# A change to a kernel

A Trainium2 kernel in raw Bass. Each change is traced through the code before it is run; then its result is given, and at the end why.

## The inputs

From the reference program:

~~~python
kernel_name = 'mk_prb_d4_jaxref_r8_775e81'
~~~

The reference program's inputs, by name, type and shape:

~~~text
L0_attn_inputs: float32 [16, 256, 128]
L0_attn_W_in: float32 [128, 512]
L0_attn_K_conv: float32 [4, 1, 256]
L0_attn_b_conv: float32 [256]
L0_attn_W_x: float32 [128, 96]
L0_attn_W_dt: float32 [64, 256]
L0_attn_b_dt: float32 [256]
L0_attn_A_log: float32 [256, 16]
L0_attn_D: float32 [256]
L0_attn_W_out: float32 [256, 128]
L0_attn_b_out: float32 [128]
L0_ffn_norm_weight: float32 [128]
L0_ffn_router_weight: float32 [16, 128]
L0_ffn_router_bias: float32 [16]
L0_ffn_fc1_weight: float32 [12, 512, 128]
L0_ffn_fc1_bias: float32 [12, 512]
L0_ffn_fc2_weight: float32 [12, 128, 512]
L0_ffn_fc2_bias: float32 [12, 128]
L0_ffn_constant_vectors: float32 [2, 128]
L1_attn_Wq: float32 [128, 128]
L1_attn_bq: float32 [128]
L1_attn_Wk: float32 [128, 128]
L1_attn_bk: float32 [128]
L1_attn_Wv: float32 [128, 128]
L1_attn_bv: float32 [128]
L1_attn_Wo: float32 [128, 128]
L1_attn_bo: float32 [128]
L1_ffn_w1: float32 [8, 352, 128]
L1_ffn_w2: float32 [8, 128, 352]
L1_ffn_w3: float32 [8, 352, 128]
L1_ffn_new_w1: float32 [1, 352, 128]
L1_ffn_new_w2: float32 [1, 128, 352]
L1_ffn_new_w3: float32 [1, 352, 128]
L1_ffn_gate_weight: float32 [8, 128]
L1_ffn_new_gate_weight: float32 [1, 128]
L1_ffn_gate_bias: float32 [1]
L2_attn_w_qkv: float32 [128, 384]
L2_attn_b_qkv: float32 [384]
L2_attn_a_q: float32 [8, 16]
L2_attn_b_q: float32 [16, 8]
L2_attn_a_v: float32 [8, 16]
L2_attn_b_v: float32 [16, 8]
L2_attn_w_proj: float32 [128, 128]
L2_attn_b_proj: float32 [128]
L2_ffn_ln_g: float32 [128]
L2_ffn_ln_b: float32 [128]
L2_ffn_attn_w: float32 [128, 128]
L2_ffn_attn_b: float32 [128]
L2_ffn_gate_w: float32 [128, 8]
L2_ffn_w1: float32 [8, 128, 512]
L2_ffn_b1: float32 [8, 512]
L2_ffn_w2: float32 [8, 512, 128]
L2_ffn_b2: float32 [8, 128]
L2_ffn_next_w: float32 [128, 128]
L2_ffn_next_b: float32 [128]
L3_attn_ln_g: float32 [128]
L3_attn_ln_b: float32 [128]
L3_attn_W_in: float32 [128, 640]
L3_attn_b_in: float32 [640]
L3_attn_W_out: float32 [256, 128]
L3_attn_b_out: float32 [128]
L3_attn_gamma_q: float32 [128]
L3_attn_beta_q: float32 [128]
L3_attn_gamma_k: float32 [128]
L3_attn_beta_k: float32 [128]
L3_ffn_wg: float32 [128, 8]
L3_ffn_w1: float32 [8, 128, 512]
L3_ffn_b1: float32 [8, 512]
L3_ffn_w2: float32 [8, 512, 128]
L3_ffn_b2: float32 [8, 128]
~~~

## The kernel

This version passes the check below. Parts that the changes do not touch are left out, as marked.

~~~python
from collections import namedtuple
from contextlib import ExitStack, contextmanager
import concourse.bass as bass
from concourse import mybir
F32 = mybir.dt.float32
BF16 = mybir.dt.bfloat16
I32 = mybir.dt.int32
ALU = mybir.AluOpType
ACT = mybir.ActivationFunctionType
AX_X = mybir.AxisListType.X
P = 128
D = 128
BATCH, T = 16, 256
N = BATCH * T
NT = N // P
QT = T // P
# ... lines 17 to 21 left out
EXP_CENTRE = 2e-6
DI, DS, DTR, TAPS = 256, 16, 64, 4
DC = DI // P
# ... lines 25 to 35 left out
    def __init__(self, eng, sem, base=0):
        self.eng, self.sem, self.base, self.n = eng, sem, base, 0
    def add(self, ins):
        self.n += 1
        ins.then_inc(self.sem, 1)
    def wait(self):
        self.eng.wait_ge(self.sem, self.base + self.n)
    def step(self, ins):
        self.add(ins)
        self.wait()
@contextmanager
def section(nc, title, *names):
    sems = [nc.alloc_semaphore(f"{title}_{n}") for n in names]
    with ExitStack() as ctx:
        def sb(name, shape, dt=F32):
            return ctx.enter_context(nc.sbuf_tensor(f"{title}_{name}", shape, dt))
        yield namedtuple("Section", names + ("sems", "sb"))(*sems, sems, sb)
    nc.clear_and_free_semaphores(sems)
    nc.all_engine_barrier()
def rows(ap):
    return ap.rearrange("p a b -> p (a b)")
# ... lines 57 to 59 left out
        def _(sp):
            sp.dma_start(g.x[:], t["x"].rearrange("(t p) d -> p t d", p=P)).then_inc(s.x_in, 16)
            sp.wait_ge(s.x_in, 16)
# ... lines 63 to 82 left out
def normalise(nc, g, title, src, dst, dst_t, kind, scale_col=None, bias_col=None, w_row=None):
    G = 4
    with section(nc, title, "cols_in", "stats_done", "aggr_done", "var_ready", "std_ready", "rstd_step", "xn_ready",
# ... lines 86 to 94 left out
        with nc.Block() as block:
            @block.sync
            def _(sp):
                nonlocal n_cols
                for c, col in enumerate((scale_col, bias_col)):
                    if col is not None:
                        sp.dma_start(cols[:, c:c + 1], col).then_inc(s.cols_in, 16)
                        n_cols += 16
                if w_row is not None:
                    sp.dma_start(wr[:], w_row.to_broadcast([P, D])).then_inc(s.cols_in, 16)
                    n_cols += 16
# ... lines 106 to 138 left out
            def _(pe):
                for i in range(NT):
                    pe.wait_ge(s.xn_ready, i + 1)
                    ins = nc.tensor.transpose(g.ps[:, i // G, (i % G) * P:(i % G + 1) * P], dst[:, i, :], g.ident[:])
                    if i % G == G - 1:
                        ins.then_inc(s.turned, 1)
            @block.scalar
            def _(act):
# ... lines 147 to 150 left out
                for b in range(NT // G):
                    act.wait_ge(s.turned, b + 1)
                    to = dst_t[:, b * G * P:(b + 1) * G * P]
                    if scale_col is not None:
                        nc.scalar.activation(to, g.ps[:, b, :], ACT.Identity, scale=cols[:, 0:1],
                                             bias=cols[:, 1:2]).then_inc(s.t_ready, 1)
                    else:
                        nc.scalar.copy(to, g.ps[:, b, :]).then_inc(s.t_ready, 1)
                act.wait_ge(s.t_ready, NT // G)
def mamba_in(nc, g, t, u, gate):
    XZ = 8
    with section(nc, "conv", "w_in", "xz_ready", "conv_step", "act_done") as s:
# ... lines 163 to 166 left out
        with nc.Block() as block:
            @block.sync
            def _(sp):
                for dst, src in ((w, "m_w_in"), (taps, "m_taps"), (bc, "m_b_conv")):
                    sp.dma_start(dst[:], t[src]).then_inc(s.w_in, 16)
# ... lines 172 to 188 left out
            def _(dve):
                dve.wait_ge(s.w_in, 48)
                dve.sem_inc(s.conv_step, 2 * XZ)
                def body(b, p):
# ... lines 193 to 195 left out
                    for k, shift in ((1, 0), (0, -1), (2, 1), (3, 2)):
# ... lines 197 to 207 left out
                        if shift != 2:
                            step.wait()
# ... lines 210 to 212 left out
            def _(act):
                act.wait_ge(s.w_in, 48)
                nc.scalar.preload_act_table(ACT.Silu)
                act.sem_inc(s.act_done, 2)
                def body(b, p):
                    act.wait_ge(s.xz_ready, b + 1)
                    nc.scalar.activation(gate[:, :, bass.ds(b * T, T)],
                                         g.ps[:, 2 * p + 1, :].rearrange("p (c t) -> p c t", c=DC), ACT.Silu)
                    act.wait_ge(s.conv_step, b * XZ + 3 * XZ)
                    for c in range(DC):
                        ins = nc.scalar.activation(u[:, c, bass.ds(b * T, T)], acc[:, p, c, :], ACT.Silu,
# ... lines 224 to 266 stand in the diff
                pool.wait_ge(s.sel_fill, 1)
                for q in range(3):
                    v = sel[2 * DS * q:2 * DS * (q + 1), :, :]
                    nc.gpsimd.affine_select(out=v, in_=v, compare_op=ALU.not_equal, fill=1.0, base=0,
# ... lines 271 to 407 stand in the diff
    with section(nc, title, "w_in", "zeroed", "iota_done", "logits_ready", "step", "shift_ready", "exp_ready",
                 "chosen_ready", "pos_ready", "rows_ready", "scattered") as s:
        W = s.sb("router", [P, E])
        bias = s.sb("bias", [P, E])
        rev = s.sb("rev", [P, E])
        lg = s.sb("lg", [P, NT, E])
        p = s.sb("p", [P, NT, E])
# ... lines 415 to 441 left out
        with nc.Block() as block:
            @block.sync
            def _(sp):
                sp.dma_start(W[:], t[router]).then_inc(s.w_in, 16)
                if title == "route0":
                    sp.dma_start(bias[:], t["f0_router_b"].to_broadcast([P, E])).then_inc(s.w_in, 16)
                if title == "route1":
                    sp.dma_start(bias[:], t["f1_gate_b"].to_broadcast([P, E])).then_inc(s.w_in, 16)
                rep = n_rows * D // P // 512
                sp.dma_start(disp.rearrange("(p r) d -> p (r d)", p=P).rearrange("p (r c) -> p r c", c=512),
                             g.zeros[:, None, :].to_broadcast([P, rep, 512])).then_inc(s.zeroed, 16)
            n_w = 32 if title in ("route0", "route1") else 16
            @block.tensor
            def _(pe):
# ... lines 456 to 461 left out
                ch = chosen[:].rearrange("p t e -> p (t e)")
                nc.tensor.matmul(g.ps[:, 1, 0:NT * E], g.before[:], ch, start=True, stop=True)
                nc.tensor.matmul(g.ps[:, 2, 0:NT * E], g.ones_b[:], ch, start=True, stop=True).then_inc(s.pos_ready, 1)
            @block.scalar
            def _(act):
                if title == "route0":
# ... lines 468 to 470 left out
                    nc.scalar.activation(val[:, 1, :], sm[:], ACT.Sigmoid, scale=-1.0).then_inc(s.exp_ready, 1)
# ... lines 472 to 476 left out
            def _(dve):
# ... lines 478 to 483 left out
                c.wait()
# ... lines 485 to 494 left out
                if title != "route0":
                    dve.sem_inc(s.shift_ready, 1)
# ... lines 497 to 590 left out
def experts(nc, g, t, title, packed, n_exp, cap, disp, ybuf, func):
    CT, HC = cap // P, cap // 2
    W2, B1, B2, WN = FC * P, 2 * FC * P, 2 * FC * P + FC, 2 * FC * P + FC + D
    H = 2 * FC
# ... lines 595 to 601 left out
        w_in, x_in, stored = (s.w_in0, s.w_in1), (s.x_in0, s.x_in1), (s.stored0, s.stored1)
        y_ps = g.ps[:, 6:8, :].rearrange("p k c -> p (k c)")[:, 0:CT * D].rearrange("p (t d) -> p t d", d=D)
        t_ps = g.ps[:, 4:6, :].rearrange("p k c -> p (k c)")[:, 0:cap]
        def each(eng, body):
            with eng.Fori(0, n_exp // 2 - 1) as it:
                for p in range(2):
                    body(it * 2 + p, it, p, False)
            body(n_exp - 2, n_exp // 2 - 1, 0, False)
            body(n_exp - 1, n_exp // 2 - 1, 1, True)
        with nc.Block() as block:
            @block.sync
            def _(sp):
                def body(e, it, p, last):
                    sp.wait_ge(s.turned, e + 1)
                    sp.dma_start(xin[:, p], disp[bass.ds(e * cap, cap), :].rearrange("(t p) d -> p t d", p=P)
                                 ).then_inc(x_in[p], 16)
                    sp.wait_ge(s.y_out, e + 1)
                    sp.dma_start(w[:, p], t[packed][bass.ds(e, 1)].rearrange("a p n -> (a p) n")).then_inc(w_in[p], 16)
                each(sp, body)
# ... lines 621 to 677 left out
            def _(pool):
                def body(e, it, p, last):
                    pool.wait_ge(s.y_out, e + 3)
                    pool.dma_start(ybuf[bass.ds(e * cap, cap), :].rearrange("(t p) d -> p t d", p=P),
                                   yo[:, p]).then_inc(stored[p], 16)
                each(pool, body)
                for p in range(2):
                    pool.wait_ge(stored[p], n_exp // 2 * 16)
# ... lines 686 to 694 left out
            def _(sp):
                if xr is not None:
                    sp.dma_start(cv[:], t["f0_const"].to_broadcast([P, 2, D])).then_inc(s.cv_in, 16)
            @block.gpsimd
            def _(pool):
                for i in range(NT):
                    for k in range(top):
                        pool.indirect_dma_start(gb[:, k, i, :], None, ybuf,
                                                bass.IndirectOffsetOnAxis(ap=r.rows_i[:, k, i:i + 1], axis=0),
                                                bounds_check=ybuf.shape[0] - 1,
                                                oob_is_err=False).then_inc(gathered[i // GRP], 16)
# ... lines 706 to 725 left out
def grouped(nc, g, t, disp, ybuf, r):
    NJ = TILES1
    with section(nc, "grouped", "w_in", "x_in0", "x_in1", "turned", "xt_ready", "ab_ready", "a_ready", "h_ready",
# ... lines 729 to 738 left out
        def each(eng, body):
            with eng.Fori(0, NJ // 2 - 1) as it:
                for p in range(2):
                    body(it * 2 + p, it, p, False)
            body(NJ - 2, NJ // 2 - 1, 0, False)
            body(NJ - 1, NJ // 2 - 1, 1, True)
        with nc.Block() as block:
            @block.sync
            def _(sp):
                sp.dma_start(w13[:], t["f1_w13"]).then_inc(s.w_in, 16)
                sp.dma_start(w2[:], t["f1_w2"]).then_inc(s.w_in, 16)
                def body(j, it, p, last):
                    sp.wait_ge(s.turned, j + 1)
                    sp.dma_start(xin[:, p, :], disp[bass.ds(j * P, P), :]).then_inc(x_in[p], 16)
                each(sp, body)
            @block.tensor
            def _(pe):
# ... lines 756 to 771 left out
                def body(j, it, p, last):
# ... lines 773 to 788 left out
                    ins.then_inc(s.y_ready, 1)
# ... lines 790 to 793 left out
            def _(act):
                nc.scalar.preload_act_table(ACT.Silu)
                act.sem_inc(s.ht_ready, 2)
                def body(j, it, p, last):
# ... lines 798 to 804 left out
                    nc.scalar.copy(ht[0:n, p, 2, :], g.ps[0:n, 4 * p + 3, 2 * P:3 * P]).then_inc(s.ht_ready, 1)
                each(act, body)
            @block.vector
            def _(dve):
                dve.sem_inc(s.y_out, 2)
                dve.sem_inc(s.h_ready, 2)
# ... lines 811 to 813 left out
                def body(j, it, p, last):
# ... lines 815 to 820 left out
                    dve.wait_ge(s.y_ready, j + 1)
# ... lines 822 to 826 left out
            def _(pool):
                def body(j, it, p, last):
                    pool.wait_ge(s.y_out, j + 3)
                    pool.dma_start(ybuf[bass.ds(j * P, P), :], yo[:, p, :]).then_inc(stored[p], 16)
                each(pool, body)
                for p in range(2):
                    pool.wait_ge(stored[p], NJ // 2 * 16)
# ... lines 834 to 859 left out
def moe3(nc, g, t):
    with ExitStack() as c:
        r = Names()
        r.rows_i = c.enter_context(nc.sbuf_tensor("rows3", [P, 1, NT], I32))
        r.w = c.enter_context(nc.sbuf_tensor("w3", [P, 1, NT], F32))
        disp = nc.dram_tensor("disp3", (E3 * CAP3, D), F32, kind="Internal").ap()
        ybuf = nc.dram_tensor("ybuf3", (E3 * CAP3, D), F32, kind="Internal").ap()
        route(nc, g, t, "route3", g.xn, g.xn_t, "f3_gate", E3, 1, CAP3, 0, disp, r)
# ... lines 868 to 870 left out
def project_parts(nc, g, t, title, wq, bq, wk, bk, q_parts, k_parts):
    CH = 512
    NCH = N // CH
    with section(nc, title, "w_in", "mm_ready", "y_done", "high_done", "rem_done", "mid_done", "low_done", "stored0",
                 "stored1") as s:
        w = s.sb("w", [P, 2, D])
        b = s.sb("b", [P, 2])
        y = s.sb("y", [P, 2, 2, CH])
# ... lines 879 to 891 stand in the diff
                for i, (wn, bn) in enumerate(((wq, bq), (wk, bk))):
                    sp.dma_start(w[:, i, :], wn).then_inc(s.w_in, 16)
                    sp.dma_start(b[:, i:i + 1], bn).then_inc(s.w_in, 16)
                with sp.Fori(0, NCH // 2) as it:
                    for p in range(2):
                        at = sp.snap((it * 2 + p) * CH)
                        sp.wait_ge(s.low_done, it * 2 + p + 1)
                        for m, out in ((0, q_parts), (1, k_parts)):
                            sp.dma_start(out[:, :, bass.ds(at, CH)].rearrange("a r t -> r a t"),
                                         parts[:, p, :, m]).then_inc(stored[p], 16)
                for p in range(2):
                    sp.wait_ge(stored[p], NCH // 2 * 32)
            @block.tensor
            def _(pe):
                pe.wait_ge(s.w_in, 64)
                pe.sem_inc(s.y_done, 2)
                def stage(ch, turn, p, now, prev):
                    if now:
                        pe.wait_ge(s.y_done, ch + 1)
                        for m in range(2):
# ... lines 912 to 918 stand in the diff
                def stage(ch, turn, p, now, prev):
                    if now:
                        dve.wait_ge(s.mm_ready, ch + 1)
                        for m in range(2):
                            ins = nc.vector.tensor_scalar(y[:, p, m, :], g.ps[:, 2 * p + m, :], b[:, m:m + 1], None,
                                                          ALU.add)
                        ins.then_inc(s.y_done, 1)
                    if prev:
                        dve.wait_ge(s.mid_done, ch)
                        nc.vector.tensor_tensor(parts[:, 1 - p, 2], rem[:, 1 - p], parts[:, 1 - p, 1],
                                                ALU.subtract).then_inc(s.low_done, 1)
                    if now:
# ... lines 931 to 937 stand in the diff
                    if now:
                        if not isinstance(turn, int):
                            act.wait_ge(stored[p], turn * 32)
                        act.wait_ge(s.y_done, ch + 3)
# ... lines 942 to 948 stand in the diff
    QH = P // 4
    NG = H // 4
    RING = 4
    AHEAD = 2
    FIRST_MAX = 5
    with section(nc, title, "w_in", "filled", "consts", "qk_in00", "qk_in01", "qk_in10", "qk_in11",
                 "xb_ready", "v_ready", "vx_ready",
# ... lines 956 to 958 left out
        wo_s = s.sb("wo", [P, NG, D])
# ... lines 960 to 964 left out
        vx = s.sb("vx", [P, 2, QT, H, QH])
# ... lines 966 to 978 left out
        def each(eng, stage):
# ... lines 980 to 992 left out
        with nc.Block() as block:
            @block.sync
            def _(sp):
                for dst, src in ((wv_s, wv), (wo_s, wo), (bv_s, bv), (bo_s, bo)):
                    sp.dma_start(dst[:], src).then_inc(s.w_in, 16)
# ... lines 998 to 1011 left out
                with sp.Fori(0, HALF - 1) as it:
                    for p in range(2):
                        at = sp.snap((it * 2 + p + 2) * T)
# ... lines 1015 to 1030 left out
            def _(pe):
                pe.wait_ge(s.w_in, 64)
                pe.wait_ge(s.consts, 2)
                pe.sem_inc(s.pv_done, RING)
# ... lines 1035 to 1061 left out
                def values(b, p, h):
                    gi, r = h // 4, h % 4
# ... lines 1064 to 1076 left out
                def stage(b, loads, p, now, ahead, prev):
# ... lines 1078 to 1221 left out
            def _(sp):
                for dst, src in ((a, t[m + "_a"]), (bb, t[m + "_b"]), (eye, t[m + "_eye"]), (w, wt), (bi, b)):
                    sp.dma_start(dst[:], src).then_inc(s.in_done, 16)
# ... lines 1225 to 1259 left out
def ffn2(nc, g, t):
    MB, RUN, H = 2, N // 2 // E2, FC
    C = MB * RUN
    W2, B1, B2, WN = FC * P, 2 * FC * P, 2 * FC * P + FC, 2 * FC * P + FC + 1
    with ExitStack() as ctx:
# ... lines 1265 to 1267 left out
        with section(nc, "mlp2", "c_in", "w_in0", "w_in1", "a_ready", "xa_ready", "h_ready", "act_done", "y_ready",
# ... lines 1269 to 1281 left out
            def each(eng, body):
                with eng.Fori(0, E2 // 2 - 1) as it:
                    for p in range(2):
                        body(it * 2 + p, it, p, False)
                body(E2 - 2, E2 // 2 - 1, 0, False)
                body(E2 - 1, E2 // 2 - 1, 1, True)
            with nc.Block() as block:
                @block.sync
                def _(sp):
                    for dst, src in ((aw, "f2_aw"), (nw, "f2_nw"), (ab, "f2_ab"), (nb, "f2_nb")):
                        sp.dma_start(dst[:], t[src]).then_inc(s.c_in, 16)
                    def body(e, it, p, last):
                        sp.wait_ge(s.yt_ready, e + 1)
                        sp.dma_start(w[:, p], t["f2_packed"][bass.ds(e, 1)].rearrange("a p n -> (a p) n")
                                     ).then_inc(w_in[p], 16)
                    each(sp, body)
# ... lines 1298 to 1329 left out
                def _(act):
                    nc.scalar.preload_act_table(ACT.Gelu)
                    def body(e, it, p, last):
                        act.wait_ge(s.y_ready, e)
                        for f in range(FC):
                            act.wait_ge(s.h_ready, e * H + f + 1)
                            nc.scalar.activation(ht[:, f, :], g.ps[:, 1 + f, 0:C], ACT.Gelu,
                                                 bias=w[:, p, B1 + f:B1 + f + 1]).then_inc(s.act_done, 1)
# ... lines 1338 to 1343 left out
                def _(dve):
# ... lines 1345 to 1352 left out
                    def body(e, it, p, last):
# ... lines 1354 to 1360 left out
                        xs = g.x[:].rearrange("p (m t) d -> p m (t d)", m=MB)[:, :, bass.ds(e * RUN, RUN)]
# ... lines 1362 to 1365 left out
def attn3(nc, g, t):
    EC = EG // P
    with ExitStack() as ctx:
# ... lines 1369 to 1371 left out
        with section(nc, "gau", "w_in", "xb_ready", "p_ready", "act_done", "qk_ready", "s_ready", "relu_done",
                     "a_ready", "o_ready", "g_ready", "f_ready", "x_step") as s:
            w = s.sb("w", [P, 2 * EG + D])
            bu = s.sb("bu", [P, EC])
# ... lines 1376 to 1387 left out
            at = s.sb("at", [P, QT, T])
            gt = s.sb("gt", [P, EC, T])
            def each(eng, stage):
                stage(0, 1, False, True)
                with eng.Fori(0, BATCH // 2 - 1) as it:
                    for p in range(2):
                        stage(it * 2 + p, p, True, True)
                stage(BATCH - 2, 0, True, True)
                stage(BATCH - 1, 1, True, False)
            with nc.Block() as block:
                @block.sync
                def _(sp):
                    for dst, src in ((w, "a3_w"), (bu, "a3_bu"), (bz, "a3_bz"), (bv, "a3_bv"), (qk, "a3_qk"),
                                     (wo, "a3_wo"), (bo, "a3_bo")):
                        sp.dma_start(dst[:], t[src]).then_inc(s.w_in, 16)
                @block.gpsimd
                def _(pool):
                    def stage(b, p, now, ahead):
                        if ahead:
                            nb = b + 1 if now else b
                            pool.wait_ge(s.p_ready, nb)
                            nc.gpsimd.tensor_copy(xb[:], x3_t[:, bass.ds(nb * T, T)]).then_inc(s.xb_ready, 1)
                    each(pool, stage)
                @block.tensor
                def _(pe):
                    pe.wait_ge(s.w_in, 112)
                    def stage(b, p, now, ahead):
# ... lines 1415 to 1435 left out
                        if now:
# ... lines 1437 to 1443 left out
                            ins.then_inc(s.o_ready, 1)
# ... lines 1445 to 1455 left out
                def _(act):
                    act.wait_ge(s.w_in, 112)
                    nc.scalar.preload_act_table(ACT.Silu)
                    def stage(b, p, now, ahead):
                        if ahead:
# ... lines 1461 to 1466 left out
                            for c in range(EC):
                                nc.scalar.activation(ut[:, np_, c, :], g.ps[:, 0, c * T:(c + 1) * T], ACT.Silu,
                                                     bias=bu[:, c:c + 1])
# ... lines 1470 to 1473 left out
                def _(dve):
                    dve.wait_ge(s.w_in, 112)
                    vv = nc.vector
                    def stage(b, p, now, ahead):
                        nb, np_ = (b + 1, 1 - p) if now else (b, 0)
                        if now:
# ... lines 1480 to 1483 left out
                            dve.wait_ge(s.o_ready, b)
                            vv.tensor_tensor(at[:], rl[:], rl[:], ALU.mult).then_inc(s.a_ready, 1)
# ... lines 1486 to 1490 left out
                        if now:
                            dve.wait_ge(s.o_ready, b + 1)
# ... lines 1493 to 1496 left out
                            xs = g.x[:, bass.ds(b * QT, QT), :]
                            vv.tensor_tensor(xs, xs, g.ps[:, 5, 0:QT * D].rearrange("p (k d) -> p k d", k=QT),
                                             ALU.add).then_inc(s.x_step, 1)
                            dve.wait_ge(s.x_step, b * 2 + 1)
                            vv.tensor_tensor(xs, xs, g.xn[:, bass.ds(b * QT, QT), :], ALU.add).then_inc(s.x_step, 1)
                    each(dve, stage)
def mamba(nc, g, t):
# ... lines 1504 to 1511 stand in the diff
        def _(sp):
            sp.dma_start(out.rearrange("(t p) d -> p t d", p=P), g.x[:]).then_inc(s.stored, 16)
            sp.wait_ge(s.stored, 16)
def program(nc, t, out, parts=None):
    with ExitStack() as ctx:
        def sb(name, shape, dt=F32):
            return ctx.enter_context(nc.sbuf_tensor(name, shape, dt))
        g = Names()
        g.ps = ctx.enter_context(nc.psum_tensor("banks", [P, 8, 512], F32))
        g.x = sb("x_tok", [P, NT, D])
        g.xn = sb("xn_tok", [P, NT, D])
        g.xn_t = sb("xn_t", [P, N])
        g.ident = sb("ident", [P, P])
        g.ident_b = sb("ident_b", [P, P], BF16)
        g.ones_b = sb("ones_b", [P, P], BF16)
        g.before = sb("before", [P, P], BF16)
# ... lines 1528 to 1533 left out
        for layer, blocks in enumerate(((mamba, moe0), (attn1, moe1), (attn2, ffn2), (attn3, moe3))):
            wanted = [f for f, kind in zip(blocks, "af") if parts is None or f"{layer}{kind}" in parts]
            if wanted:
                normalise(nc, g, f"norm{layer}", g.x, g.xn, g.xn_t, "ln")
# ... lines 1538 to 1540 left out
def layouts(i):
    import numpy as np
    def c(a):
        return np.ascontiguousarray(a)
    def cols(a):
        return c(np.asarray(a).reshape(-1, P).T)
    o = {"x": c(np.asarray(i["L0_attn_inputs"]).reshape(N, D))}
    w_x = np.asarray(i["L0_attn_W_x"])
# ... lines 1549 to 1557 stand in the diff
    o["m_w_out"] = c(np.asarray(i["L0_attn_W_out"]).reshape(DC, P, D).transpose(1, 0, 2))
    o["m_b_out"] = c(np.asarray(i["L0_attn_b_out"])[None, :])
    def pack(w1, b1, w2, b2):
        w1, b1, w2, b2 = (np.asarray(a) for a in (w1, b1, w2, b2))
        e, _, f = w1.shape
        return c(np.concatenate([
            w1, w2.reshape(e, f // P, P, D).transpose(0, 2, 1, 3).reshape(e, P, -1),
            b1.reshape(e, f // P, P).transpose(0, 2, 1), np.broadcast_to(b2[:, None, :], (e, P, D))], axis=2))
    o["f0_norm"] = c(np.asarray(i["L0_ffn_norm_weight"])[None, :])
    o["f0_router"] = c(np.asarray(i["L0_ffn_router_weight"]).T)
    o["f0_router_b"] = c(np.asarray(i["L0_ffn_router_bias"])[None, :])
    o["f0_const"] = c(np.asarray(i["L0_ffn_constant_vectors"])[None])
    o["f0_packed"] = pack(np.asarray(i["L0_ffn_fc1_weight"]).transpose(0, 2, 1), i["L0_ffn_fc1_bias"],
                          np.asarray(i["L0_ffn_fc2_weight"]).transpose(0, 2, 1), i["L0_ffn_fc2_bias"])
    w1, w2, w3, gate = (np.concatenate([np.asarray(i["L1_ffn_" + k]), np.asarray(i["L1_ffn_new_" + k])])
                        for k in ("w1", "w2", "w3", "gate_weight"))
    o["f1_gate"] = c(gate.T)
    o["f1_gate_b"] = c(np.concatenate([np.zeros(E1 - 1, np.float32), np.asarray(i["L1_ffn_gate_bias"])])[None, :])
# ... lines 1576 to 1609 left out
    w_in, b_in = np.asarray(i["L3_attn_W_in"]), np.asarray(i["L3_attn_b_in"])
# ... lines 1611 to 1632 left out
~~~

## The check

Each version is built for the chip and then run in the instruction-level simulator with its race detector on. The run must end, and the outputs must be finite and agree with the reference within bounds. A version can fail by a data race, a semaphore race, a deadlock, NaN or inf, wrong values, a read of memory that it has not written, or a refusal by the build. The simulator fills memory that was never written with NaN and refuses most reads of bytes that still belong to an earlier tile. The race detector takes semaphore waits and drains, with what follows from them, as order. Queue order serves between TensorE's matmuls and transposes, except in the row-tile case below; on another engine it does not order a compute instruction's write after an earlier compute instruction's read, whatever the distance. It also counts as data races, when nothing orders them, two engines on one PSUM bank and 32-partition quadrant, reads included; two matmuls from different row tiles of one tiling mode into one bank and quadrant; and two Pool instructions in which different Q7 cores both read or both write the same 16 partitions, the cores being counted from each operand's start partition. A wait on an engine's compute instruction covers its earlier compute instructions. Most reads of SBUF or PSUM bytes last written under another tensor's name are refused, padding included.

## Change 1, to the kernel above

~~~diff
--- before.py
+++ after.py
@@ -224,43 +224,146 @@
                                                    bias=bc[:, c:c + 1])
                     ins.then_inc(s.act_done, 1)
                 batches(act, body)
-def mamba_scan(nc, g, t, u, gate):
+def in_turn(eng, n, stage):
+    stage(0, 0, 0, True, False)
+    stage(1, 0, 1, True, True)
+    with eng.Fori(1, n // 2) as it:
+        for p in range(2):
+            stage(it * 2 + p, it, p, True, True)
+    stage(n, 0, 0, False, True)
+def mamba_delta(nc, g, t, delta, bc3):
+    CH = 512
+    NCH = N // CH
+    KBC = 3 * 2 * DS
+    W = 2 * DS
+    with section(nc, "delta", "w_in", "dt_ready", "dtx_done", "z_ready", "zb_done", "high_done", "rem_done",
+                 "copied", "split_done", "abs_done", "exp_done", "ln_done", "delta_done") as s:
+        w_dt_in = s.sb("w_dt_in", [P, P])
+        w_bc = s.sb("w_bc", [P, KBC])
+        w_dt = s.sb("w_dt", [P, DI])
+        b_dt = s.sb("b_dt", [P, DC])
+        dtx = s.sb("dtx", [P, 2, CH])
+        rem = s.sb("rem", [KBC, 2, CH])
+        e = s.sb("e", [P, DC, N])
+        with nc.Block() as block:
+            @block.sync
+            def _(sp):
+                for dst, src in ((w_dt_in, "m_w_dt_in"), (w_bc, "m_w_bc"), (w_dt, "m_w_dt"), (b_dt, "m_b_dt")):
+                    sp.dma_start(dst[:], t[src]).then_inc(s.w_in, 16)
+            @block.tensor
+            def _(pe):
+                pe.wait_ge(s.w_in, 64)
+                pe.sem_inc(s.rem_done, 2)
+                pe.sem_inc(s.zb_done, 2)
+                def stage(ch, turn, p, now, prev):
+                    if now:
+                        x = g.xn_t[:, bass.ds(ch * CH, CH)]
+                        pe.wait_ge(s.rem_done, ch + 1)
+                        nc.tensor.matmul(g.ps[:, 4 * p, :], w_dt_in[:], x, start=True, stop=True)
+                        nc.tensor.matmul(g.ps[0:KBC, 4 * p + 1, :], w_bc[:], x, start=True,
+                                         stop=True).then_inc(s.dt_ready, 1)
+                    if prev:
+                        q = 1 - p
+                        pe.wait_ge(s.dtx_done, ch)
+                        pe.wait_ge(s.zb_done, ch)
+                        for c in range(DC):
+                            ins = nc.tensor.matmul(g.ps[:, 4 * q + 2 + c, :], w_dt[:, c * P:(c + 1) * P], dtx[:, q],
+                                                   start=True, stop=True)
+                        ins.then_inc(s.z_ready, 1)
+                in_turn(pe, NCH, stage)
+            @block.vector
+            def _(dve):
+                dve.wait_ge(s.w_in, 64)
+                dve.sem_inc(s.split_done, 1)
+                def stage(ch, turn, p, now, prev):
+                    q = 1 - p
+                    if now:
+                        dve.wait_ge(s.dt_ready, ch + 1)
+                        nc.vector.tensor_copy(dtx[:, p], g.ps[:, 4 * p, :]).then_inc(s.dtx_done, 1)
+                    if prev:
+                        dve.wait_ge(s.z_ready, ch)
+                        for c in range(DC):
+                            ins = nc.vector.tensor_scalar(delta[:, c, bass.ds((ch - 1) * CH, CH)],
+                                                          g.ps[:, 4 * q + 2 + c, :], b_dt[:, c:c + 1], None, ALU.add)
+                        ins.then_inc(s.zb_done, 1)
+                    if now:
+                        if prev:
+                            dve.wait_ge(s.split_done, ch)
+                        dve.wait_ge(s.high_done, ch + 1)
+                        nc.vector.tensor_tensor(rem[:, p], g.ps[0:KBC, 4 * p + 1, :], bc3[:, bass.ds(ch * CH, CH)],
+                                                ALU.subtract).then_inc(s.rem_done, 1)
+                    if prev:
+                        dve.wait_ge(s.copied, ch)
+                        low = bc3[2 * W:3 * W, bass.ds((ch - 1) * CH, CH)]
+                        nc.vector.tensor_tensor(low, rem[2 * W:3 * W, q], low, ALU.subtract).then_inc(s.split_done, 1)
+                in_turn(dve, NCH, stage)
+                with dve.Fori(0, NCH) as ch:
+                    dve.wait_ge(s.ln_done, ch + 1)
+                    d = delta[:, :, bass.ds(ch * CH, CH)]
+                    nc.vector.scalar_tensor_tensor(out=d, in0=d, scalar=0.0, in1=e[:, :, bass.ds(ch * CH, CH)],
+                                                   op0=ALU.max, op1=ALU.add).then_inc(s.delta_done, 1)
+            @block.scalar
+            def _(act):
+                nc.scalar.preload_act_table(ACT.Exp)
+                def stage(ch, turn, p, now, prev):
+                    if now:
+                        act.wait_ge(s.dt_ready, ch + 1)
+                        to = bass.ds(ch * CH, CH)
+                        nc.scalar.copy(bc3[:, to], g.ps[0:KBC, 4 * p + 1, :]).then_inc(s.high_done, 1)
+                    if prev:
+                        act.wait_ge(s.zb_done, ch + 2)
+                        at = bass.ds((ch - 1) * CH, CH)
+                        nc.scalar.activation(e[:, :, at], delta[:, :, at], ACT.Abs).then_inc(s.abs_done, 1)
+                    if now:
+                        act.wait_ge(s.rem_done, ch + 3)
+                        to = bass.ds(act.snap(ch * CH), CH)
+                        nc.scalar.copy(bc3[W:2 * W, to], rem[W:2 * W, p])
+                        nc.scalar.copy(bc3[2 * W:3 * W, to], rem[2 * W:3 * W, p]).then_inc(s.copied, 1)
+                    if prev:
+                        act.wait_ge(s.abs_done, ch)
+                        at = bass.ds(act.snap((ch - 1) * CH), CH)
+                        nc.scalar.activation(e[:, :, at], e[:, :, at], ACT.Exp, scale=-1.0).then_inc(s.exp_done, 1)
+                in_turn(act, NCH, stage)
+                act.wait_ge(s.exp_done, NCH)
+                nc.scalar.preload_act_table(ACT.Ln)
+                with act.Fori(0, NCH) as ch:
+                    at = bass.ds(ch * CH, CH)
+                    nc.scalar.activation(e[:, :, at], e[:, :, at], ACT.Ln, bias=1.0).then_inc(s.ln_done, 1)
+def mamba_scan(nc, g, t, u, gate, delta, bc3):
     NG, GN = 4, DS // 4
     KBC = 3 * 2 * DS
-    with section(nc, "scan", "w_in", "sel_fill", "sel_done", "neg_a", "dtbc_ready", "dtx_ready", "bc_step", "z_ready",
-                 "act_step", "zr_step", "b_ready", "c_ready", "bu_used", "da_ready", "scan_step", "hc_ready",
-                 "y_ready", "yg_ready", "o_ready", "x_done", "z_free", "hc_free") as s:
-        w_dt_in = s.sb("w_dt_in", [P, DTR])
-        w_bc = s.sb("w_bc", [P, KBC])
-        w_dt = s.sb("w_dt", [DTR, DI])
-        b_dt = s.sb("b_dt", [P, DC])
+    with section(nc, "scan", "w_in", "sel_fill", "sel_done", "neg_a", "b_ready", "c_ready", "bu_used", "diag_done",
+                 "da_ready", "scan_step", "hc_ready", "y_ready", "yg_ready", "o_ready", "x_done", "du_ready") as s:
         a_neg = s.sb("a_neg", [P, DC, DS])
         d_col = s.sb("d_col", [P, DC])
+        d_diag = s.sb("d_diag", [P, DC, P])
         w_out = s.sb("w_out_m", [P, DC, D])
         b_out = s.sb("b_out_m", [1, D])
         sel = s.sb("state_sel", [KBC, 2 * DS, P], BF16)
-        dtx = s.sb("dtx", [DTR, T])
-        bc3 = s.sb("bc3", [KBC, T], BF16)
-        rem = s.sb("bc_rem", [KBC, T])
-        zr = s.sb("zr", [P, DC, T])
-        e1 = s.sb("e1", [P, DC, T])
         exp_centre = s.sb("exp_centre", [P, 1])
-        delta = s.sb("delta", [P, DC, T])
-        du = s.sb("du", [P, DC, T])
-        da = s.sb("da", [P, 2, GN, T])
-        bu = s.sb("bu", [P, 2, GN, T])
-        h = s.sb("h", [P, 2, GN, T])
-        hc = s.sb("hc", [P, 2, GN, T])
+        du = s.sb("du", [P, 2, DC, T])
+        da = s.sb("da", [P, DC, GN, T])
+        bu = s.sb("bu", [P, GN, T])
+        h = s.sb("h", [P, GN, T])
+        hc = s.sb("hc", [P, DC, GN, T])
         yg = s.sb("yg", [P, DC, T])
         b_ps = g.ps[:, 0:2, :].rearrange("p k (n t) -> p (k n) t", t=T)
         c_ps = g.ps[:, 2:4, :].rearrange("p k (n t) -> p (k n) t", t=T)
+        W_IN = 4 * 16
+        SEL = 5
+        def y_ps(c):
+            return g.ps[:, 4 + c, 0:T]
+        def each(eng, stage):
+            stage(0, 0, True, False)
+            with eng.Fori(0, BATCH // 2 - 1) as it:
+                for q in range(2):
+                    stage(it * 2 + 1 + q, (1 + q) % 2, False, False)
+            stage(BATCH - 1, 1, False, True)
         with nc.Block() as block:
             @block.sync
             def _(sp):
-                for dst, src in ((w_dt_in, "m_w_dt_in"), (w_bc, "m_w_bc"), (w_dt, "m_w_dt"), (b_dt, "m_b_dt"),
-                                 (a_neg, "m_a_log"), (d_col, "m_d"), (w_out, "m_w_out"), (b_out, "m_b_out")):
+                for dst, src in ((a_neg, "m_a_log"), (d_col, "m_d"), (w_out, "m_w_out"), (b_out, "m_b_out")):
                     sp.dma_start(dst[:], t[src]).then_inc(s.w_in, 16)
-            W_IN = 8 * 16
             @block.gpsimd
             def _(pool):
                 nc.gpsimd.memset(sel[:], 0.0).then_inc(s.sel_fill, 1)
@@ -271,137 +374,131 @@
                                             pattern=[[-1, 2 * DS], [0, P]],
                                             channel_multiplier=1).then_inc(s.sel_done, 1)
                     pool.wait_ge(s.sel_done, q + 1)
-                nc.gpsimd.memset(exp_centre[:], EXP_CENTRE); nc.gpsimd.memset(da[:, :, :, 0:1], 0.0).then_inc(s.sel_done, 1)
+                nc.gpsimd.memset(da[:, :, :, 0:1], 0.0).then_inc(s.sel_done, 1)
+                nc.gpsimd.memset(exp_centre[:], EXP_CENTRE).then_inc(s.sel_done, 1)
+                def stage(b, p, first, last):
+                    if not first:
+                        pool.wait_ge(s.bu_used, b * 2 * NG - 2 * NG + 2)
+                    nc.gpsimd.tensor_tensor(du[:, p], delta[:, :, bass.ds(b * T, T)], u[:, :, bass.ds(b * T, T)],
+                                            ALU.mult).then_inc(s.du_ready, 1)
+                each(pool, stage)
             @block.tensor
             def _(pe):
                 pe.wait_ge(s.w_in, W_IN)
-                pe.wait_ge(s.sel_done, 4)
-                with pe.Fori(0, BATCH) as b:
-                    x = g.xn_t[:, bass.ds(b * T, T)]
-                    pe.wait_ge(s.z_free, b + 1)
-                    nc.tensor.matmul(g.ps[0:DTR, 6, 0:T], w_dt_in[:], x, start=True, stop=True)
-                    nc.tensor.matmul(g.ps[0:KBC, 6, T:2 * T], w_bc[:], x, start=True,
-                                     stop=True).then_inc(s.dtbc_ready, 1)
-                    pe.wait_ge(s.dtx_ready, b + 1)
-                    pe.wait_ge(s.x_done, b + 1)
-                    for c in range(DC):
-                        ins = nc.tensor.matmul(g.ps[:, 7, c * T:(c + 1) * T], w_dt[:, c * P:(c + 1) * P], dtx[:],
+                pe.wait_ge(s.sel_done, SEL)
+                pe.wait_ge(s.diag_done, 1)
+                def spread_b(b, gi):
+                    for n in range(GN):
+                        ins = nc.tensor.matmul(b_ps[:, n, :], sel[:, gi * GN + n, :], bc3[:, bass.ds(b * T, T)],
                                                start=True, stop=True)
-                    ins.then_inc(s.z_ready, 1)
-                    pe.wait_ge(s.bc_step, b * 5 + 5)
-                    for gi in range(NG + 1):
-                        if gi < NG:
-                            pe.wait_ge(s.bu_used, b * 2 * NG + 2 * gi + 2)
-                            for n in range(GN):
-                                ins = nc.tensor.matmul(b_ps[:, n, :], sel[:, gi * GN + n, :], bc3[:],
-                                                       start=True, stop=True)
-                            ins.then_inc(s.b_ready, 1)
-                        if gi > 0:
-                            for c in range(DC):
-                                pe.wait_ge(s.hc_ready, b * 2 * NG + 2 * (gi - 1) + c + 1 + 2)
-                                for n in range(GN):
-                                    ins = nc.tensor.matmul(g.ps[:, 4 + c, 0:T], g.ident[:], hc[:, c, n, :],
-                                                           start=(gi == 1 and n == 0), stop=(gi == NG and n == GN - 1))
-                                ins.then_inc(s.y_ready, 1)
-                        if gi < NG:
-                            pe.wait_ge(s.hc_ready, b * 2 * NG + 2 * gi + 2)
-                            for n in range(GN):
-                                ins = nc.tensor.matmul(c_ps[:, n, :], sel[:, DS + gi * GN + n, :], bc3[:],
-                                                       start=True, stop=True)
-                            ins.then_inc(s.c_ready, 1)
-                    pe.wait_ge(s.yg_ready, (b + 1) * DC)
+                    ins.then_inc(s.b_ready, 1)
+                def sum_states(b, gi, c):
+                    if gi == 0:
+                        pe.wait_ge(s.yg_ready, b)
+                        nc.tensor.matmul(y_ps(c), d_diag[:, c, :], u[:, c, bass.ds(b * T, T)], start=True,
+                                         stop=False)
+                    for n in range(GN):
+                        ins = nc.tensor.matmul(y_ps(c), g.ident[:], hc[:, c, n, :], start=False,
+                                               stop=(gi == NG - 1 and n == GN - 1))
+                    ins.then_inc(s.y_ready, 1)
+                def project(b):
+                    pe.wait_ge(s.yg_ready, b)
+                    pe.wait_ge(s.x_done, b)
                     for k in range(QT):
                         o = g.ps[:, 7, k * D:(k + 1) * D]
                         for c in range(DC):
                             nc.tensor.matmul(o, yg[:, c, k * P:(k + 1) * P], w_out[:, c, :], start=(c == 0), stop=False)
                         ins = nc.tensor.matmul(o, g.ones_row[:], b_out[:], start=False, stop=True)
                     ins.then_inc(s.o_ready, 1)
+                def stage(b, p, first, last):
+                    for gi in range(NG):
+                        k = b * NG + gi
+                        pe.wait_ge(s.hc_ready, k * 2 + 2)
+                        for n in range(GN):
+                            ins = nc.tensor.matmul(c_ps[:, n, :], sel[:, DS + gi * GN + n, :],
+                                                   bc3[:, bass.ds(b * T, T)], start=True, stop=True)
+                        ins.then_inc(s.c_ready, 1)
+                        if gi > 0:
+                            sum_states(b, gi - 1, 1)
+                        elif not first:
+                            sum_states(b - 1, NG - 1, 1)
+                        if not (last and gi == NG - 1):
+                            pe.wait_ge(s.bu_used, k * 2 + 4)
+                            if gi < NG - 1:
+                                spread_b(b, gi + 1)
+                            else:
+                                spread_b(b + 1, 0)
+                        pe.wait_ge(s.hc_ready, k * 2 + 3)
+                        sum_states(b, gi, 0)
+                        if gi == 1 and not first:
+                            project(b)
+                spread_b(0, 0)
+                each(pe, stage)
+                pe.wait_ge(s.hc_ready, BATCH * NG * 2 + 2)
+                sum_states(BATCH - 1, NG - 1, 1)
+                project(BATCH)
             @block.scalar
             def _(act):
                 act.wait_ge(s.w_in, W_IN)
                 nc.scalar.preload_act_table(ACT.Exp)
                 nc.scalar.activation(a_neg[:], a_neg[:], ACT.Exp).then_inc(s.neg_a, 1)
                 act.wait_ge(s.neg_a, 2)
-                act.wait_ge(s.sel_done, 4)
-                with act.Fori(0, BATCH) as b:
-                    act.wait_ge(s.zr_step, b * 4 + 2)
-                    step = Chain(act, s.act_step, b * 3)
-                    step.step(nc.scalar.activation(e1[:], zr[:], ACT.Abs))
-                    step.step(nc.scalar.activation(e1[:], e1[:], ACT.Exp, scale=-1.0))
-                    step.add(nc.scalar.activation(e1[:], e1[:], ACT.Ln, bias=1.0))
-                    act.wait_ge(s.zr_step, b * 4 + 3)
+                act.wait_ge(s.sel_done, SEL)
+                def stage(b, p, first, last):
                     for gi in range(NG):
                         for c in range(DC):
                             act.wait_ge(s.scan_step, b * 2 * NG + 2 * gi + c + 1)
+                            at = b * T + 1 if isinstance(b, int) else act.snap(b * T + 1)
                             for n in range(GN):
-                                ins = nc.scalar.activation(da[:, c, n, 1:T], delta[:, c, 1:T], ACT.Exp,
-                                                           scale=a_neg[:, c, gi * GN + n:gi * GN + n + 1], bias=exp_centre[:])
+                                ins = nc.scalar.activation(da[:, c, n, 1:T], delta[:, c, bass.ds(at, T - 1)],
+                                                           ACT.Exp, scale=a_neg[:, c, gi * GN + n:gi * GN + n + 1],
+                                                           bias=exp_centre[:])
                             ins.then_inc(s.da_ready, 1)
+                each(act, stage)
             @block.vector
             def _(dve):
                 dve.wait_ge(s.w_in, W_IN)
+                for c in range(DC):
+                    ins = nc.vector.tensor_scalar(d_diag[:, c, :], g.ident[:], d_col[:, c:c + 1], None, ALU.mult)
+                ins.then_inc(s.diag_done, 1)
                 dve.wait_ge(s.neg_a, 1)
                 nc.vector.tensor_scalar(a_neg[:], a_neg[:], -1.0, None, ALU.mult).then_inc(s.neg_a, 1)
-                for sem, n in ((s.x_done, 1), (s.bu_used, 2), (s.hc_ready, 2), (s.scan_step, 2), (s.z_free, 1),
-                               (s.hc_free, 2)):
+                for sem, n in ((s.x_done, 1), (s.bu_used, 2), (s.hc_ready, 2), (s.scan_step, 2), (s.y_ready, 2)):
                     dve.sem_inc(sem, n)
-                with dve.Fori(0, BATCH) as b:
-                    dve.wait_ge(s.dtbc_ready, b + 1)
-                    dve.wait_ge(s.c_ready, b * NG)
-                    nc.vector.tensor_copy(dtx[:], g.ps[0:DTR, 6, 0:T]).then_inc(s.dtx_ready, 1)
-                    raw = g.ps[0:KBC, 6, T:2 * T]
-                    step = Chain(dve, s.bc_step, b * 5)
-                    W = 2 * DS
-                    step.step(nc.vector.tensor_copy(bc3[:], raw))
-                    step.step(nc.vector.tensor_tensor(rem[:], raw, bc3[:], ALU.subtract))
-                    step.step(nc.vector.tensor_copy(bc3[W:2 * W, :], rem[W:2 * W, :]))
-                    step.step(nc.vector.tensor_copy(bc3[2 * W:3 * W, :], rem[2 * W:3 * W, :]))
-                    step.step(nc.vector.tensor_tensor(bc3[2 * W:3 * W, :], rem[2 * W:3 * W, :], bc3[2 * W:3 * W, :],
-                                                      ALU.subtract))
-                    dve.wait_ge(s.z_ready, b + 1)
-                    zs = Chain(dve, s.zr_step, b * 4)
-                    for c in range(DC):
-                        zs.add(nc.vector.tensor_scalar(zr[:, c, :], g.ps[:, 7, c * T:(c + 1) * T], b_dt[:, c:c + 1],
-                                                       None, ALU.add))
-                    zs.wait()
-                    dve.wait_ge(s.act_step, b * 3 + 3)
-                    zs.step(nc.vector.scalar_tensor_tensor(out=delta[:], in0=zr[:], scalar=0.0, in1=e1[:],
-                                                           op0=ALU.max, op1=ALU.add))
-                    zs.step(nc.vector.tensor_tensor(du[:], delta[:], u[:, :, bass.ds(b * T, T)], ALU.mult))
-                    dve.sem_inc(s.z_free, 1)
+                def gated(b):
+                    dve.wait_ge(s.y_ready, b * 2 * NG + 2)
+                    nc.vector.tensor_tensor(yg[:], g.ps[:, 4:6, 0:T],
+                                            gate[:, :, bass.ds((b - 1) * T, T)], ALU.mult).then_inc(s.yg_ready, 1)
+                def add(b):
+                    dve.wait_ge(s.o_ready, b)
+                    xs = g.x[:, bass.ds((b - 1) * QT, QT), :]
+                    nc.vector.tensor_tensor(xs, xs, g.ps[:, 7, 0:QT * D].rearrange("p (k d) -> p k d", k=QT),
+                                            ALU.add).then_inc(s.x_done, 1)
+                def stage(b, p, first, last):
+                    dve.wait_ge(s.du_ready, b + 1)
                     for gi in range(NG):
                         for c in range(DC):
                             k = b * 2 * NG + 2 * gi + c + 1
                             if c == 0:
                                 dve.wait_ge(s.b_ready, b * NG + gi + 1)
-                            nc.vector.tensor_tensor(bu[:, c, :, :], b_ps,
-                                                    du[:, c:c + 1, :].to_broadcast([P, GN, T]),
+                            nc.vector.tensor_tensor(bu[:], b_ps, du[:, p, c:c + 1, :].to_broadcast([P, GN, T]),
                                                     ALU.mult).then_inc(s.bu_used, 1)
                             dve.wait_ge(s.bu_used, k + 2)
                             dve.wait_ge(s.da_ready, k)
-                            nc.vector.tensor_tensor_scan(h[:, c].rearrange("p n t -> p (n t)"),
-                                                         da[:, c].rearrange("p n t -> p (n t)"),
-                                                         bu[:, c].rearrange("p n t -> p (n t)"), 0.0,
+                            nc.vector.tensor_tensor_scan(rows(h[:]), rows(da[:, c]), rows(bu[:]), 0.0,
                                                          ALU.mult, ALU.add).then_inc(s.scan_step, 1)
                             dve.wait_ge(s.scan_step, k + 2)
                             if c == 0:
+                                if gi == 0 and not first:
+                                    gated(b)
                                 dve.wait_ge(s.c_ready, b * NG + gi + 1)
-                            dve.wait_ge(s.y_ready, b * 2 * NG + 2 * gi + c if gi else b * 2 * NG)
-                            nc.vector.tensor_tensor(hc[:, c, :, :], h[:, c, :, :], c_ps,
-                                                    ALU.mult).then_inc(s.hc_ready, 1)
-                    for c in range(DC):
-                        dve.wait_ge(s.y_ready, b * 2 * NG + 2 * (NG - 1) + c + 1)
-                        nc.vector.scalar_tensor_tensor(out=zr[:, c, :], in0=u[:, c, bass.ds(b * T, T)],
-                                                       scalar=d_col[:, c:c + 1], in1=g.ps[:, 4 + c, 0:T],
-                                                       op0=ALU.mult, op1=ALU.add).then_inc(s.hc_free, 1)
-                    dve.wait_ge(s.hc_free, b * 2 + 4)
-                    for c in range(DC):
-                        nc.vector.tensor_tensor(yg[:, c, :], zr[:, c, :], gate[:, c, bass.ds(b * T, T)],
-                                                ALU.mult).then_inc(s.yg_ready, 1)
-                    dve.wait_ge(s.o_ready, b + 1)
-                    xs = g.x[:, bass.ds(b * QT, QT), :]
-                    nc.vector.tensor_tensor(xs, xs, g.ps[:, 7, 0:QT * D].rearrange("p (k d) -> p k d", k=QT),
-                                            ALU.add).then_inc(s.x_done, 1)
+                            dve.wait_ge(s.y_ready, k)
+                            nc.vector.tensor_tensor(hc[:, c, :, :], h[:], c_ps, ALU.mult).then_inc(s.hc_ready, 1)
+                        if gi == 1 and not first:
+                            add(b)
+                each(dve, stage)
+                gated(BATCH)
+                add(BATCH)
 def route(nc, g, t, title, src, src_t, router, n_exp, top, cap, first, disp, r):
     E, K = n_exp, top
     n_rows = disp.shape[0]
@@ -879,13 +976,6 @@
         rem = s.sb("rem", [P, 2, 2, CH])
         parts = s.sb("parts", [P, 2, 3, 2, CH], BF16)
         stored = (s.stored0, s.stored1)
-        def each(eng, stage):
-            stage(0, 0, 0, True, False)
-            stage(1, 0, 1, True, True)
-            with eng.Fori(1, NCH // 2) as it:
-                for p in range(2):
-                    stage(it * 2 + p, it, p, True, True)
-            stage(NCH, 0, 0, False, True)
         with nc.Block() as block:
             @block.sync
             def _(sp):
@@ -912,7 +1002,7 @@
                             ins = nc.tensor.matmul(g.ps[:, 2 * p + m, :], w[:, m, :], g.xn_t[:, bass.ds(ch * CH, CH)],
                                                    start=True, stop=True)
                         ins.then_inc(s.mm_ready, 1)
-                each(pe, stage)
+                in_turn(pe, NCH, stage)
             @block.vector
             def _(dve):
                 dve.wait_ge(s.w_in, 64)
@@ -931,7 +1021,7 @@
                         dve.wait_ge(s.high_done, ch + 1)
                         nc.vector.tensor_tensor(rem[:, p], y[:, p], parts[:, p, 0], ALU.subtract
                                                 ).then_inc(s.rem_done, 1)
-                each(dve, stage)
+                in_turn(dve, NCH, stage)
             @block.scalar
             def _(act):
                 def stage(ch, turn, p, now, prev):
@@ -942,7 +1032,7 @@
                         nc.scalar.copy(parts[:, p, 0], y[:, p]).then_inc(s.high_done, 1)
                         act.wait_ge(s.rem_done, ch + 1)
                         nc.scalar.copy(parts[:, p, 1], rem[:, p]).then_inc(s.mid_done, 1)
-                each(act, stage)
+                in_turn(act, NCH, stage)
 def attention(nc, g, title, wv, bv, wo, bo, q_parts, k_parts, causal, scale, pool_job=None):
     NB = 3 if causal else 4
     H = HEADS
@@ -1504,8 +1594,11 @@
     with ExitStack() as c:
         u = c.enter_context(nc.sbuf_tensor("u", [P, DC, N], F32))
         gate = c.enter_context(nc.sbuf_tensor("gate", [P, DC, N], F32))
+        delta = c.enter_context(nc.sbuf_tensor("delta", [P, DC, N], F32))
+        bc3 = c.enter_context(nc.sbuf_tensor("bc3", [3 * 2 * DS, N], BF16))
         mamba_in(nc, g, t, u, gate)
-        mamba_scan(nc, g, t, u, gate)
+        mamba_delta(nc, g, t, delta, bc3)
+        mamba_scan(nc, g, t, u, gate, delta, bc3)
 def store(nc, g, out):
     with section(nc, "store", "stored") as s, nc.Block() as block:
         @block.sync
@@ -1549,9 +1642,9 @@
     o["m_w_in"] = c(i["L0_attn_W_in"])
     o["m_taps"] = c(np.asarray(i["L0_attn_K_conv"])[:, 0, :].reshape(TAPS, DC, P).transpose(2, 1, 0))
     o["m_b_conv"] = cols(i["L0_attn_b_conv"])
-    o["m_w_dt_in"] = c(w_x[:, :DTR])
+    o["m_w_dt_in"] = c(np.pad(w_x[:, :DTR], ((0, 0), (0, P - DTR))))
     o["m_w_bc"] = c(np.concatenate([w_x[:, DTR:]] * 3, axis=1))
-    o["m_w_dt"] = c(i["L0_attn_W_dt"])
+    o["m_w_dt"] = c(np.pad(np.asarray(i["L0_attn_W_dt"]), ((0, P - DTR), (0, 0))))
     o["m_b_dt"] = cols(i["L0_attn_b_dt"])
     o["m_a_log"] = c(np.asarray(i["L0_attn_A_log"]).reshape(DC, P, DS).transpose(1, 0, 2))
     o["m_d"] = cols(i["L0_attn_D"])
~~~

### Trace

1. Hunks in order.
- `in_turn` is lifted to module level.
- New `mamba_delta` (section "delta") uses banks 0 to 7, `dtx`, `rem`, `e`, `delta`, `bc3` and thirteen semaphores.
- `mamba_scan` drops dt/bc/delta work, single-buffers `bu` and `h`, and doubles `du`, which Pool now makes. It adds `d_diag`, preset `y_ready`, a two-stage `each`, and reordered PE/DVE work on banks 0-3, 4-5 and 7.
- Pool's `da` and `exp_centre` memsets now increment separately.
- `project_parts` uses `in_turn(…, NCH, …)`.
- `mamba` allocates `delta` and `bc3` and calls `mamba_delta`.
- `layouts` pads `m_w_dt_in` to 128 columns and `m_w_dt` to 128 rows.

2. `in_turn` with n=8: stages 0, 1, then `Fori(1, 4)` gives 2..7, then stage 8 with only prev and p=0, so q=1 is chunk 7's half. For `project_parts` this equals the removed `each`.

3. Delta on PE. `rem_done` is preset to 2. Stage ch waits `rem_done` ch+1, so chunk ch-2 has been subtracted: ch=0 waits 1, ch=2 waits 3, ch=7 waits 8. Banks 4p and 4p+1 are then free. DVE read 4p earlier on its queue, and ACT's read of 4p+1 is covered by DVE's `high_done` wait. The z matmul for chunk ch-1 waits `zb_done` ch, which with preset 2 is chunk ch-3's read of the same pair (2,3 or 6,7). `dtx_done` ch is chunk ch-1's copy. No bank is shared between engines without an edge.

4. Can `dtx[:, p]` be rewritten under the PE? DVE waits `dt_ready` ch+1. That matmul follows chunk ch-2's z matmuls on PE, and a wait covers earlier ones.

5. Is `rem` overwritten early? At stage ch, DVE waits `split_done` ch; preset 1 plus chunks 0..ch-2 gives ch. Chunk ch-2's split itself waited `copied` ch-1, so both ACT copies had read. Stage 1 waits 1, the preset, and uses the other half. DVE's read of its own `rem` goes through `rem_done`, ACT, `copied`.

6. Splitting: rows 0:32 keep the high part, 32:64 become bf16(rem), 64:96 become bf16(rem) and then rem minus that. ACT waits `rem_done` ch+3 before overwriting the rows DVE's subtraction read. Starts 32 and 64 match on both operands, so DVE's two SBUF inputs share a quadrant. The values match the old `Chain`.

7. Could presets from PE mix with DVE increments in ACT's `rem_done`/`zb_done` waits? ACT at ch=0 wants 3 = 2+1. DVE's first increment follows `dt_ready`, hence PE's presets, and its next needs ACT's later `high_done`. No other set reaches 3. At ch=1, `zb_done` 3 is 2 plus chunk 0.

8. Deadlock in delta? DVE stage ch needs z of ch-1 (PE has dtx ch-1 and zb ch-3), then `high_done` ch+1, the first act of ACT's stage ch. ACT's stage ch-1 finished on `rem_done` ch+2 and `abs_done` ch-1, both already issued. `copied` ch comes from ACT stage ch-1. The chain advances, and stage 8 has no now part.

9. Activations: Abs after `zb_done`, Exp after `abs_done` ch, Ln after `exp_done` 8, DVE's max after `ln_done` ch+1. Each in-place step has its wait. DVE overwriting `delta` follows ACT's Abs read through `ln_done`. ACT reads no DMA'd tensor here.

10. `act.snap` is reached with plain integers at stages 0, 1 and 8, whereas the scan guards this with `isinstance(b, int)`. Does snap take an integer? Printed uses elsewhere sit inside Fori, and the Trainium skill does not say. This stays an unsettled build risk.

11. Padding: columns 64..127 of `m_w_dt_in` are zero, so dtx rows 64..127 are finite zeros, and `m_w_dt`'s matching rows are zero. The sum is unchanged. Shapes [128,128] and [128,256] match the tiles.

12. Space in delta, KiB: x, xn, xn_t 48; u, gate, delta 96; bc3 8; e 32; dtx and rem 8; weights about 2. That is 194, plus a few for constants, some of them unprinted, against about 208. Scan is 152 plus sel 8, du 4, da 8, bu 4, h 4, hc 8, yg 2 and small tiles about 3: 193 plus constants. Neither comes within 5 KiB from printed lines.

13. Scan, Pool. `du[:, p]` for b waits `bu_used` 8(b-1)+2: preset 2 plus all batches to b-2. At b=1 that is 2, an untouched half; at b=15 it is 114. `each` gives p = 0,1,0,…,1. SEL=5 counts three selects and two memsets. The selects are each waited on, and later Pool writes all start at partition 0, so the core mapping agrees. All operands are SBUF.

14. `h` is now single. `hc` for c=0 reads h, then c=1's scan writes it; DVE queue order does not serve. Between them comes the bu write with `dve.wait_ge(s.bu_used, k + 2)`. That bu instruction is issued after the hc one, so the wait covers the h read. `bu` is rewritten only after `scan_step` k+2.

15. `hc[c]` reuse: DVE waits `y_ready` k=2kk+c+1. With preset 2, sum (kk-1,c) brings exactly that: kk=0 gives 1 and 2, kk=1 gives 3 and 4, kk=63 gives 127 and 128. ACT's `da` waits `scan_step` j+1, preset 2, meaning scan j-2.

16. PSUM in scan. The C spread at kk waits `hc_ready` 2kk+2, all previous hc reads of banks 2-3. The B spread waits `bu_used` 2kk+4, both bu reads of banks 0-1. For y banks, `gated(b)` waits `y_ready` 8b+2, every sum of batch b-1; PE's `start=True` for b waits `yg_ready` b. Each bank holds one open group, opened by `d_diag`, then hc added with start=False. Bank 7: `project(b)` waits `x_done` b, preset 1.

17. Hang at the batch edge? PE at (b,0) does C, then `sum_states(b-1,3,1)` without needing DVE's new work, so `gated(b)` proceeds. hc(b,0,0) follows, then bu for c=1, which meets 2kk+4, and PE sums c=0. At gi=1, `project(b)` needs only hc c=0, and DVE's `add(b)` follows hc c=1. The tail is hc_ready 130 = 2+128, the last sum, `gated(16)` waiting 130, `project(16)`, then `add(16)`. yg's rewrite follows `o_ready` of the previous add.

18. Values: d_diag transposed times u is D·u, summed with the states and then gated, as before. `rows` gets three-dimensional views. `gated` has one PSUM input. `du[:, p, c:c+1, :]` is [P,1,T], broadcast to four. `da` column 0 is zero, written before `da_ready` through ACT's SEL wait.

19. Weighing: every buffer reuse and wait traced closes. The riskiest new access is the single `h` rewritten behind `hc`, closed by `dve.wait_ge(s.bu_used, k + 2)`. What remains is a build question about snap on an integer and register use by repeated snaps in the scan. The forecast is a pass, with a build refusal the main alternative.

Verdict before the run: it passes the check (chance of passing: 79 in 100).

### Result

The version passed the check.

## Why change 1 passed

A near version failed with a semaphore race:

~~~text
SemaphoreRace: Pool (I-938) waits for semaphore $102 scan_sel_done >= 1, which can be met by DVE (I-1727) (incremented it to 1) and also by Pool (I-932) (incremented it to 2): on hardware the wait may pass after either.
~~~

From that version to this one (the hunks that bear on the fault; 6 others are left out):

~~~diff
--- before.py
+++ after.py
@@ -331,6 +333,6 @@
     NG, GN = 4, DS // 4
     KBC = 3 * 2 * DS
-    with section(nc, "scan", "w_in", "sel_fill", "sel_done", "neg_a", "b_ready", "c_ready", "bu_used", "da_ready",
-                 "scan_step", "hc_ready", "y_ready", "yg_ready", "o_ready", "x_done", "du_ready") as s:
+    with section(nc, "scan", "w_in", "sel_fill", "sel_done", "neg_a", "b_ready", "c_ready", "bu_used", "diag_done",
+                 "da_ready", "scan_step", "hc_ready", "y_ready", "yg_ready", "o_ready", "x_done", "du_ready") as s:
         a_neg = s.sb("a_neg", [P, DC, DS])
         d_col = s.sb("d_col", [P, DC])
@@ -349,7 +351,7 @@
         c_ps = g.ps[:, 2:4, :].rearrange("p k (n t) -> p (k n) t", t=T)
         W_IN = 4 * 16
-        READY = 6
-        def y_ps(p, c):
-            return g.ps[:, 4 + p, c * T:(c + 1) * T]
+        SEL = 5
+        def y_ps(c):
+            return g.ps[:, 4 + c, 0:T]
         def each(eng, stage):
             stage(0, 0, True, False)
@@ -384,5 +386,6 @@
             def _(pe):
                 pe.wait_ge(s.w_in, W_IN)
-                pe.wait_ge(s.sel_done, READY)
+                pe.wait_ge(s.sel_done, SEL)
+                pe.wait_ge(s.diag_done, 1)
                 def spread_b(b, gi):
                     for n in range(GN):
@@ -440,11 +444,12 @@
                 nc.scalar.activation(a_neg[:], a_neg[:], ACT.Exp).then_inc(s.neg_a, 1)
                 act.wait_ge(s.neg_a, 2)
-                act.wait_ge(s.sel_done, READY)
+                act.wait_ge(s.sel_done, SEL)
                 def stage(b, p, first, last):
                     for gi in range(NG):
                         for c in range(DC):
                             act.wait_ge(s.scan_step, b * 2 * NG + 2 * gi + c + 1)
+                            at = b * T + 1 if isinstance(b, int) else act.snap(b * T + 1)
                             for n in range(GN):
-                                ins = nc.scalar.activation(da[:, c, n, 1:T], delta[:, c, bass.ds(b * T + 1, T - 1)],
+                                ins = nc.scalar.activation(da[:, c, n, 1:T], delta[:, c, bass.ds(at, T - 1)],
                                                            ACT.Exp, scale=a_neg[:, c, gi * GN + n:gi * GN + n + 1],
                                                            bias=exp_centre[:])
@@ -456,12 +461,12 @@
                 for c in range(DC):
                     ins = nc.vector.tensor_scalar(d_diag[:, c, :], g.ident[:], d_col[:, c:c + 1], None, ALU.mult)
-                ins.then_inc(s.sel_done, 1)
+                ins.then_inc(s.diag_done, 1)
                 dve.wait_ge(s.neg_a, 1)
                 nc.vector.tensor_scalar(a_neg[:], a_neg[:], -1.0, None, ALU.mult).then_inc(s.neg_a, 1)
                 for sem, n in ((s.x_done, 1), (s.bu_used, 2), (s.hc_ready, 2), (s.scan_step, 2), (s.y_ready, 2)):
                     dve.sem_inc(sem, n)
-                def gated(b, p):
+                def gated(b):
                     dve.wait_ge(s.y_ready, b * 2 * NG + 2)
-                    nc.vector.tensor_tensor(yg[:], g.ps[:, 4 + p, :].rearrange("p (c t) -> p c t", c=DC),
+                    nc.vector.tensor_tensor(yg[:], g.ps[:, 4:6, 0:T],
                                             gate[:, :, bass.ds((b - 1) * T, T)], ALU.mult).then_inc(s.yg_ready, 1)
                 def add(b):
~~~

The easiest place to break was the startup count on `sel_done`. Pool waits on its own running count after each select: `pool.wait_ge(s.sel_done, q + 1)`. DVE builds `d_diag` in parallel, after only `w_in`. In the near version DVE ended that with `ins.then_inc(s.sel_done, 1)`, and PE and ACT waited for `READY = 6`. Six is the full sum, so those two waits could pass only after every increment. Pool's wait for 1 could pass after a single increment from either engine. The message names it: Pool (I-938) wants `scan_sel_done >= 1`, and either DVE (I-1727) or Pool (I-932) can supply it. I-932 is likely the first `affine_select`.

Here DVE does `ins.then_inc(s.diag_done, 1)`. Only Pool raises `sel_done`: three selects and two memsets, hence `SEL = 5`. PE, the reader of `d_diag`, adds `pe.wait_ge(s.diag_done, 1)`; ACT does not read `d_diag` and needs only `SEL`. The deciding rule, that a wait which one increment can meet and also another, with nothing to order the two, is a semaphore race, comes from the message.

The single `h` holds as well: `dve.wait_ge(s.bu_used, k + 2)` waits on a multiply issued after the previous `hc` product, so it covers that read.

On a chip. No chip run of this version is shown, and a pass in the simulator leaves that open.

The trace in hindsight. The forecast was right. Steps 13 to 17 carried it: recounted, `y_ready` k is 2kk+c+1, Pool's wait at b=15 is 114, and the tail is 130. The gap is in step 13. It counts "three selects and two memsets" correctly, but never asks whether another engine also raises `sel_done` under Pool's partial waits, and no step traces `diag_done`. Step 7 asked that question for `rem_done` and `zb_done` only. Step 10 left `act.snap` on a plain integer open; the passing build settles it, along with step 19's register doubt. Step 12 leans partly on unprinted constants, and the build settles the space too.

To carry over. When setup work on a second engine is added to a kernel, check that its increment cannot stand in for a counted one at another engine's wait for a partial count, as it cannot when it is ordered after each of those waits or after the increments that the wait counts; a consumer's full-sum wait does not protect those earlier waits.
